# A change to a kernel

A Trainium2 kernel in raw Bass. Each change is traced through the code before it is run; then its result is given, and at the end why.

## The inputs

The reference program's inputs, by name, type and shape:

~~~text
x: float32 [100000, 128]
src: int32 [50000]
dst: int32 [50000]
edge_attr_64: float32 [50000, 64]
edge_type_64: int32 [50000]
edge_weight: float32 [50000]
L0_gnn_weight: float32 [128, 128]
L0_gnn_weight_edge: float32 [64, 128]
L0_gnn_bias: float32 [128]
L1_gnn_W: float32 [2, 128, 64]
L1_gnn_b: float32 [2, 64]
L1_gnn_fc: float32 [2, 64, 1]
L1_gnn_bf: float32 [2]
L1_gnn_a_src: float32 [2, 64]
L1_gnn_a_dst: float32 [2, 64]
L2_gnn_W_self: float32 [128, 128]
L2_gnn_b_self: float32 [128]
L2_gnn_W_msg: float32 [128, 128]
L2_gnn_b_msg: float32 [128]
L2_gnn_rel_emb: float32 [64, 128]
L2_gnn_gamma: float32 [128]
L2_gnn_beta: float32 [128]
L3_gnn_Wq: float32 [128, 128]
L3_gnn_bq: float32 [128]
L3_gnn_Wk: float32 [128, 128]
L3_gnn_bk: float32 [128]
L3_gnn_Wv: float32 [128, 128]
L3_gnn_bv: float32 [128]
L3_gnn_Wd: float32 [8, 1]
L3_gnn_bd: float32 [8]
L3_gnn_Wo: float32 [128, 128]
L3_gnn_bo: float32 [128]
~~~

## The kernel

This version passes the check below. Parts that the changes do not touch are left out, as marked.

~~~python
import numpy as np
from contextlib import ExitStack
import concourse.bass as bass
from concourse import mybir
F32 = mybir.dt.float32
I32 = mybir.dt.int32
BF16 = mybir.dt.bfloat16
ALU = mybir.AluOpType
ACT = mybir.ActivationFunctionType
AX = mybir.AxisListType
P = 128
N = 100000
E = 50000
C = 128
D = 64
HEADS = 8
HD = C // HEADS
U = 8
NB = -(-E // (P * U))
T = NB * U
EP = P * T
FULL = E // T
REST = E - FULL * T
SKIP = 1 << 20
BIG = 1e30
EPS = 1e-5
LO = 512
HI = 256
ALPHA = 0.2
FLAGS = 5
CONT, FIRST, RSQRT, RDEG, TYPE = range(FLAGS)
SLICE_PARTS, SLICES = 80, 50
# ... lines 33 to 43 stand in the diff
    body(Step(0, 0))
    body(Step(0, 1))
    pairs_end = (blocks - 3) // 2
    with eng.Fori(1, pairs_end) as k:
        body(Step(k, 0))
        body(Step(k, 1))
    for blk in range(2 * pairs_end, blocks + lag):
# ... lines 51 to 62 stand in the diff
def settle(eng, sem):
    eng.sem_inc(sem, 1)
class Chain:
    def __init__(self, sem, per):
        self.sem, self.per = sem, per
    def at(self, step):
        self.base, self.n = step.blk * self.per, 0
    def base_of(self, step):
        return step.blk * self.per
    def done(self, instruction):
        instruction.then_inc(self.sem, 1)
        self.n += 1
        assert self.n <= self.per
        return self.base + self.n
    def end(self, step):
        return (step.blk + 1) * self.per
class Line:
    def __init__(self, eng, sem):
        self.eng, self.sem, self.n = eng, sem, 0
# ... lines 82 to 85 left out
def middle(vector, n):
    return vector.unsqueeze(1).to_broadcast([vector.shape[0], n, vector.shape[1]])
# ... lines 88 to 105 left out
class Phase:
    def __init__(self, K, name):
        self.K, self.name = K, name
# ... lines 109 to 120 left out
    def sem(self, name):
        self.sems.append(self.K.nc.alloc_semaphore(f"{self.name}_{name}"))
        return self.sems[-1]
    def block(self):
        return self.stack.enter_context(self.K.nc.Block())
def declare(K):
    K.X = dram(K, "node_states", (N + EP, C))
    K.HOP = dram(K, "hop1_rows", (N, D))
    K.AGG = dram(K, "relation_rows", (N, C))
# ... lines 130 to 187 left out
def setup_tables(K):
    nc, A = K.nc, K.A
    with Phase(K, "setup") as ph:
# ... lines 191 to 222 left out
        def _(pool):
            pool.memset(K.ones[:, :], 1.0).then_inc(consts, 1)
            pool.memset(K.eps[:, :], EPS).then_inc(consts, 1)
            pool.iota(K.iota64[:, :], pattern=[[1, D]], base=0, channel_multiplier=0,
                      allow_small_or_imprecise_dtypes=True).then_inc(consts, 1)
            pool.wait_ge(consts, 1)
            for target, compare, step in ((K.ident, ALU.is_equal, 1), (K.below, ALU.is_gt, 1),
                                          (K.above, ALU.is_gt, -1)):
                pool.affine_select(out=target[:, :], in_=K.ones[:, :], compare_op=compare, fill=0.0,
                                   base=0, pattern=[[step, P]], channel_multiplier=-step).then_inc(consts, 1)
# ... lines 233 to 238 left out
        def _(pe):
            pe.wait_ge(consts, 6)
            pe.wait_ge(weights_loaded, 16 * 11)
            for n, (source, rows, _) in enumerate(turns):
                wait(pe, copied, n)
                pe.transpose(pT[:, 0:rows], source[0:rows, :], K.ident[0:rows, 0:rows]).then_inc(pe_step, 1)
# ... lines 245 to 248 left out
        def _(dve):
            line = Line(dve, dve_step)
            for n, (_, rows, target) in enumerate(turns):
                dve.wait_ge(pe_step, n + 1)
                dve.tensor_copy(target, pT[:, 0:rows]).then_inc(copied, 1)
            for n, (_, _, target) in enumerate(products):
                dve.wait_ge(pe_step, len(turns) + n + 1)
                dve.tensor_copy(target[:, :], pT[0:D, 0:C]).then_inc(copied, 1)
# ... lines 257 to 259 left out
            for a, target in ((K.vec["L1_gnn_a_dst"], K.w1[:, 2 * D:2 * D + 2]),
                              (K.vec["L1_gnn_a_src"], K.w1r[:, :])):
                line(dve.tensor_tensor(prod[:, :], K.w1[:, 0:C], a[:, :], ALU.mult))
                line(dve.tensor_reduce(target, prod[:, :].rearrange("p (h d) -> p h d", h=2), AX.X, ALU.add))
            b1, fc, bf = K.vec["L1_gnn_b"], K.vec["L1_gnn_fc"], K.vec["L1_gnn_bf"]
            line(dve.tensor_tensor(t1[:, :], b1[:, :], fc[:, :], ALU.mult))
            line(dve.tensor_reduce(t3[:, :], t1[:, :].rearrange("p (h d) -> p h d", h=2), AX.X, ALU.add))
# ... lines 267 to 278 left out
def sort_by_dst(K):
    nc = K.nc
    with Phase(K, "check") as ph:
# ... lines 282 to 294 left out
        def _(dve):
# ... lines 296 to 298 left out
            dve.tensor_reduce(fall_count[:, :], falls[:, :], AX.X, ALU.add).then_inc(counted, 1)
# ... lines 300 to 305 left out
def load_payload(sp, payload, table):
    return sp.dma_start(payload[:, :, :].rearrange("p t c -> p (t c)"),
                        bass.AP(table.tensor, 0, [[T * 4, P], [1, (T + 2) * 4]]))
def gather_features(K):
    nc = K.nc
    with Phase(K, "features") as ph:
# ... lines 312 to 314 left out
        rows = ph.sb("rows", [P, 2, U, D])
        loaded, numbered, settled = ph.sem("loaded"), ph.sem("numbered"), ph.sem("settled")
        index_in, gathered, stored = ([ph.sem(f"{n}{i}") for i in range(2)] for n in ("index_in", "gathered", "stored"))
# ... lines 318 to 329 left out
        def _(pool):
            def step(b):
                wait(pool, index_in[b.par], 16 * (b.k + 1))
                wait(pool, stored[b.par], 16 * b.k)
                settle(pool, settled)
                gather_rows(pool, K.A["edge_attr_64"], index, b.par, rows, gathered)
            sweep(pool, step)
        @block.sync
        def _(sp):
            load_payload(sp, payload, K.BY_DST).then_inc(loaded, 16)
            sp.wait_ge(numbered, 1)
            def step(b):
# ... lines 342 to 344 left out
                sp.dma_start(K.EDGE.rearrange("(p t) d -> p t d", p=P)[:, bass.ds(b.blk * U, U), :],
                             rows[:, b.par, :, :]).then_inc(stored[b.par], 16)
            sweep(sp, step)
            for i in range(2):
                sp.wait_ge(stored[i], 16 * uses(NB, i))
def sort_edges(K, name, key, target):
# ... lines 351 to 355 left out
    with Phase(K, name) as ph:
        load = [ph.sb(f"load{n}", [P, T, 4], I32) for n in range(2)]
# ... lines 358 to 382 left out
        before = ph.ps("before", [P, LO])
# ... lines 384 to 393 left out
        def _(sp):
            if by_src:
                sp.wait_ge(pads_set, 2)
                with nc.allow_non_contiguous_dma(reason="four fields of an edge side by side"):
                    for n, name in enumerate(("src", "dst", "edge_type_64", "edge_weight")):
                        a = A[name].bitcast(I32) if name == "edge_weight" else A[name]
                        sp.dma_start(load[0][0:FULL, :, n:n + 1],
# ... lines 401 to 404 left out
                body = K.BY_DST[1:EP + 1, :].rearrange("(p t) c -> p (t c)", p=P)
                sp.dma_start(body, load[0][:, :, :].rearrange("p t c -> p (t c)")).then_inc(by_dst, 16)
# ... lines 407 to 409 left out
            else:
                sp.dma_start(load[0][:, :, :].rearrange("p t c -> p (t c)"),
                             target[1:EP + 1, :].rearrange("(p t) c -> p (t c)", p=P)).then_inc(loaded, 16)
# ... lines 413 to 419 left out
        def _(act):
# ... lines 421 to 426 left out
            X, FEATURES, HOP, AGG = flat(K.X[0:N, :]), flat(K.EDGE[0:E, :]), flat(K.HOP[:, :]), flat(K.AGG[:, :])
            spare = K.X[N:N + EP, :].rearrange("(p t) d -> p (t d)", p=P)
            def copies(blk):
                act.dma_start(cut(X, blk), cut(x, blk)).then_inc(tables_set, 16)
# ... lines 431 to 438 left out
            def fill_step(b):
                wait(act, passes[1]["places"], 2 * b.blk)
                fills(b.blk)
                act.dma_start(spare[:, bass.ds(b.blk * U * C, U * C)], zeros[:, 0:U * C]).then_inc(tables_set, 16)
# ... lines 443 to 450 left out
        def _(pool):
            if by_src:
                pool.memset(zeros[:, :], 0.0).then_inc(filled, 1)
                pool.tensor_copy(fill[:, :, :], middle(K.vec["L2_gnn_b_self"][:, :], 25)).then_inc(filled, 1)
                pool.memset(edge_row[:, :], -1).then_inc(pads_set, 1)
                pool.memset(load[0][:, :, :], 0).then_inc(consts, 1)
                pool.wait_ge(consts, 1)
                pool.memset(load[0][:, :, 0:2], N).then_inc(pads_set, 1)
            else:
                pool.wait_ge(loaded, 16)
                pool.iota(load[0][:, :, 3], pattern=[[1, T]], base=0, channel_multiplier=T).then_inc(consts, 1)
# ... lines 462 to 469 left out
            pool.affine_select(out=tri[:, :], in_=K.ones[:, :], compare_op=ALU.is_ge, fill=0.0,
                               base=0, pattern=[[1, P]], channel_multiplier=-1).then_inc(consts, 1)
# ... lines 472 to 484 left out
        def _(dve):
# ... lines 486 to 488 left out
            for n, (width, op, amount) in enumerate(((LO, ALU.bitwise_and, LO - 1),
                                                     (HI, ALU.logical_shift_right, 9))):
                sems, source = passes[n], load[n]
# ... lines 492 to 507 left out
                dve.wait_ge(sems["before"], 1)
                line(dve.tensor_copy(begins[:, 0:width], before[:, 0:width]))
                dve.sem_inc(sems["copied"], 1)
                dve.wait_ge(sems["before"], 2)
# ... lines 512 to 565 left out
        def _(pe):
            pe.wait_ge(consts, 8)
            for n, width in enumerate((LO, HI)):
# ... lines 569 to 582 left out
                    .then_inc(sems["before"], 1)
                pe.wait_ge(sems["copied"], 2)
                pe.matmul(before[:, 0:width], K.ones[:, :], counts[:, 0:width], start=True, stop=True)\
                    .then_inc(sems["before"], 1)
                pe.wait_ge(sems["begun"], 1)
                def sums(b):
                    for u in range(U):
                        wait(pe, sems["ranked"], b.blk * U + u - 3)
                        wait(pe, sems["hot"], b.blk * U + u + 1)
                        settle(pe, pe_settled)
                        bank = running[:, u % 4, 0:width]
                        mine = ident[:, bass.ds(b.blk * 2 + u // GROUP, 1)].to_broadcast([P, P])
                        pe.matmul(bank, mine, begins_hi[:, 0:width], start=True, stop=False)
                        pe.matmul(bank, mine, begins_lo[:, 0:width], start=False, stop=False)
                        for earlier in range(u // GROUP * GROUP, u):
                            pe.matmul(bank, ones[:, :], onehot[:, earlier, 0:width], start=False, stop=False)
                        pe.matmul(bank, tri[:, :], onehot[:, u, 0:width], start=False, stop=True)\
                            .then_inc(sems["summed"], 1)
                sweep(pe, sums)
def order_tables(K):
    nc = K.nc
    with Phase(K, "tables") as ph:
# ... lines 605 to 615 left out
        rows = ph.ps("rows", [P, 2, P])
# ... lines 617 to 638 left out
        def _(act):
            for n, (o, _, _, _) in enumerate(orders):
# ... lines 641 to 644 left out
                act.activation(deg[:, :], carry[:, :], ACT.Identity, bias=begun[:, :]).then_inc(act_step, 1)
# ... lines 646 to 682 left out
                line(dve.tensor_tensor(d["add"][:, :], t1[:, :], spare[:, :], ALU.add))
# ... lines 684 to 708 left out
        last = chain.done(dve.bn_stats(bn[:, u, :], x[:, u, :]))
# ... lines 710 to 712 left out
    last = chain.done(dve.tensor_tensor(small["m2"], bn[:, 0:n, 2], bn[:, 0:n, 5], ALU.add))
    dve.wait_ge(chain.sem, last)
    last = chain.done(dve.tensor_tensor(small["sq"], small["diff"], small["diff"], ALU.mult))
# ... lines 716 to 718 left out
    last = chain.done(dve.reciprocal(small["rstd"], small["std"]))
# ... lines 720 to 723 left out
def stage_index(sp, buffer, source, b, sem):
    sp.dma_start(buffer[:, b.par, :], source[:, bass.ds(b.blk * U, U)]).then_inc(sem[b.par], 16)
def gather_rows(pool, table, index, par, rows, sem):
    for u in range(U):
        pool.indirect_dma_start(rows[:, par, u, :], None, table,
                                bass.IndirectOffsetOnAxis(ap=index[:, par, u:u + 1], axis=0)).then_inc(sem[par], 16)
def scatter_rows(pool, table, index, par, rows, sem, accumulate=False):
    for u in range(U):
        at = bass.IndirectOffsetOnAxis(ap=index[:, par, u:u + 1], axis=0)
        put_rows(pool, table, at, rows[:, par, u, :], accumulate).then_inc(sem[par], 16)
def put_rows(pool, table, at, rows, accumulate):
    if accumulate:
        return pool.indirect_dma_start(table, at, rows, None, bounds_check=table.shape[0] - 1,
                                       oob_is_err=True, compute_op=ALU.add)
    return pool.indirect_dma_start(table, at, rows, None, bounds_check=table.shape[0] - 1, oob_is_err=False)
# ... lines 739 to 744 left out
def edge_sum_layer(K, name, relational):
    nc, A, d = K.nc, K.A, K.order["d"]
    W = C + D
    source = K.X[0:N, :] if relational else A["x"]
    w, we = (K.wmsg, K.wrel) if relational else (K.w0, K.w0e)
    bias = K.bias2 if relational else K.vec["L0_gnn_bias"]
    target, put, put_first = (K.AGG[:, :], d["put"], d["put_first"]) if relational else \
        (K.X[:, :], d["add"], d["add_first"])
    scale = RDEG if relational else RSQRT
    with Phase(K, name) as ph:
        index = ph.sb("index", [P, 2, U], I32)
        put_index = ph.sb("put_index", [P, 2, U], I32)
        rows = ph.sb("rows", [P, 2, U, C])
# ... lines 758 to 762 left out
        result = ph.sb("result", [P, 2, U, C])
        bn = ph.sb("bn", [P, U, 6])
        small = small_tiles(ph, "norm", U)
# ... lines 766 to 768 left out
        def pair(n):
            return [ph.sem(f"{n}{i}") for i in range(2)]
# ... lines 771 to 776 left out
        sums = Chain(state, 2 * U)
# ... lines 778 to 782 left out
        def _(sp):
# ... lines 784 to 788 left out
            def step(b):
                ahead = b.ago(-2)
                if not relational:
                    wait(sp, state, sums.end(b.ago(2)))
# ... lines 793 to 803 left out
        def _(pool):
# ... lines 805 to 823 left out
            put_rows(pool, target, at, result[:, 1, 0, :], not relational).then_inc(first_sem, 16)
            pool.wait_ge(first_sem, 16)
        @block.scalar
        def _(act):
            def step(b):
# ... lines 829 to 832 left out
                wait(act, state, sums.end(b.ago(2)))
# ... lines 834 to 849 left out
        def _(pe):
# ... lines 851 to 861 left out
            def step(b):
                wait(pe, state, sums.end(b))
# ... lines 864 to 884 left out
        def _(dve):
            dve.memset(states[:, 1, U - 1, :], 0.0).then_inc(cleared, 1)
            dve.memset(head[:, :], 0.0).then_inc(cleared, 1)
            def statistics(b):
                stats.at(b)
                wait(dve, gathered[b.par], 16 * U * (b.k + 1))
                if relational:
                    wait(dve, state, sums.end(b.ago(2)))
# ... lines 893 to 900 left out
            def load_flags(b):
                wait(dve, state, sums.end(b.ago(2)))
# ... lines 903 to 907 left out
            def running_sums(b):
# ... lines 909 to 916 left out
                for u in range(U):
                    before = states[:, b.par, u - 1, :] if u else states[:, 1 - b.par, U - 1, :]
                    message = messages[:, b.par, u, :]
                    wait(dve, state, sums.base + 2 * u - 1)
# ... lines 921 to 923 left out
                    wait(dve, state, sums.base + 2 * u)
# ... lines 925 to 948 left out
            dve.wait_ge(state, sums.per * NB)
# ... lines 950 to 960 left out
def attention_inputs(K):
    nc, d = K.nc, K.order["s"]
    with Phase(K, "att_in") as ph:
        sides = ("far", "near")
        index = {s: ph.sb(f"index_{s}", [P, 2, U], I32) for s in sides}
        rows = {s: ph.sb(f"rows_{s}", [P, 2, U, C]) for s in sides}
        hidden = {s: ph.sb(f"hidden_{s}", [P, 2, U, C]) for s in sides}
# ... lines 968 to 976 left out
        def pair(n):
            return [ph.sem(f"{n}{i}") for i in range(2)]
        index_in, gathered, stored = pair("index_in"), pair("gathered"), pair("stored")
# ... lines 980 to 987 left out
        def _(sp):
# ... lines 989 to 999 left out
            def store(b):
                wait(sp, out, outs.end(b))
                for i, table in enumerate((K.H0, K.H1)):
                    sp.dma_start(table.rearrange("(p t) d -> p t d", p=P)[:, bass.ds(b.blk * U, U), :],
                                 heads[:, b.par, i, :, :]).then_inc(stored[b.par], 16)
            sweep(sp, step, lag=1)
            for i in range(2):
                sp.wait_ge(stored[i], 32 * uses(NB, i))
# ... lines 1008 to 1061 left out
        def _(dve):
# ... lines 1063 to 1073 left out
            def results(b):
                outs.at(b)
                wait(dve, mixed, 2 * (b.blk + 1))
                wait(dve, stored[b.par], 32 * b.k)
# ... lines 1078 to 1097 left out
def attention_weights(K):
    nc, d = K.nc, K.order["s"]
    with Phase(K, "att_w") as ph:
# ... lines 1101 to 1108 left out
        rows = ph.ps("rows", [P, 2, P])
        sums_ps = ph.ps("sums", [P, 2])
# ... lines 1111 to 1116 left out
        def _(pe):
            for n, (_, op) in enumerate(rounds):
                pe.wait_ge(ends_ready, n + 1)
                if op == "max":
                    pe.matmul(rows[:, 0, :], K.ones[:, :], diag[:, 0, :], start=True, stop=True)
                    pe.matmul(rows[:, 1, :], K.ones[:, :], diag[:, 1, :], start=True, stop=True)\
# ... lines 1123 to 1133 left out
        def _(dve):
# ... lines 1135 to 1138 left out
            for target, source in ((cut, cont[:, :]), (back_cut, back[:, :]), (first_cut, first[:, :]),
                                   (last_cut, d["last_seg"][:, :]), (later_cut, d["to_later"][:, :]),
                                   (earlier_cut, d["from_earlier"][:, :])):
                line(dve.tensor_scalar(target[:, :], source, BIG, -BIG, ALU.mult, ALU.add))
# ... lines 1143 to 1152 left out
            def segment_total(values, op):
# ... lines 1154 to 1168 left out
                if op == "max":
                    for m, (mask, target, edge_cut) in enumerate(((earlier_cut, in1, first_cut),
                                                                  (later_cut, in2, last_cut))):
                        line(dve.tensor_tensor(t2[:, :], mask[:, :], rows[:, m, :], ALU.add))
                        line(dve.tensor_reduce(target[:, :], t2[:, :], AX.X, ALU.max))
                        line(dve.tensor_scalar(t1[:, :], edge_cut[:, :], target[:, :], None, ALU.add))
# ... lines 1175 to 1194 left out
def running(dve, chain, b, states, messages, flags, head):
    chain.at(b)
    for u in range(U):
        before = states[:, b.par, u - 1, :] if u else states[:, 1 - b.par, U - 1, :]
        message = messages[:, b.par, u, :]
        wait(dve, chain.sem, chain.base + 2 * u - 1)
        chain.done(dve.scalar_tensor_tensor(states[:, b.par, u, :], before, flags[:, b.par, u, CONT:CONT + 1],
                                            message, ALU.mult, ALU.add))
        wait(dve, chain.sem, chain.base + 2 * u)
        chain.done(dve.scalar_tensor_tensor(head[:, :], message, flags[:, b.par, u, FIRST:FIRST + 1],
                                            head[:, :], ALU.mult, ALU.add))
def attention_hop1(K):
    nc, d = K.nc, K.order["s"]
    with Phase(K, "hop1") as ph:
# ... lines 1209 to 1214 left out
        def pair(n):
            return [ph.sem(f"{n}{i}") for i in range(2)]
        put_in, rows_in, flags_in, sent = (pair(n) for n in ("put_in", "rows_in", "flags_in", "sent"))
# ... lines 1218 to 1220 left out
        weighed, sums = Chain(weigh, 1), Chain(state, 2 * U)
        block = ph.block()
        @block.sync
        def _(sp):
# ... lines 1225 to 1227 left out
            def step(b):
                wait(sp, state, sums.end(b.ago(2)))
                sp.dma_start(messages[:, b.par, :, :],
                             K.H1.rearrange("(p t) d -> p t d", p=P)[:, bass.ds(b.blk * U, U), :])\
                    .then_inc(rows_in[b.par], 16)
                sp.dma_start(flags[:, b.par, :, :], d["flags"][:, bass.ds(b.blk * U, U), :])\
                    .then_inc(flags_in[b.par], 16)
                if b.ago(1).within(NB):
                    put_stage(b.ago(1))
            sweep(sp, step)
            put_stage(Step(NB // 2, 0))
        @block.gpsimd
        def _(pool):
            def step(b):
                wait(pool, put_in[b.par], 16 * (b.k + 1))
                wait(pool, state, sums.end(b))
# ... lines 1244 to 1249 left out
            at = bass.IndirectOffsetOnAxis(ap=d["put_first"][:, 0:1], axis=0)
# ... lines 1251 to 1253 left out
        def _(pe):
            pe.wait_ge(state, sums.per * NB)
# ... lines 1256 to 1258 left out
        def _(dve):
            dve.memset(states[:, 1, U - 1, :], 0.0).then_inc(cleared, 1)
            dve.memset(head[:, :], 0.0).then_inc(cleared, 1)
            def step(b):
# ... lines 1263 to 1269 left out
                weighed.done(dve.tensor_tensor(m, m, inner(K.att[1][:, bass.ds(b.blk * U, U)], D), ALU.mult))
                wait(dve, weigh, weighed.end(b))
                running(dve, sums, b, states, messages, flags, head)
# ... lines 1273 to 1275 left out
            dve.wait_ge(state, sums.per * NB)
            dve.tensor_tensor(states[:, 1, 0, :], over_ps[:, :], head[:, :], ALU.add).then_inc(cleared, 1)
def attention_hop2(K):
    nc, d = K.nc, K.order["s"]
    b1, fc, bf = K.vec["L1_gnn_b"], K.vec["L1_gnn_fc"], K.vec["L1_gnn_bf"]
    with Phase(K, "hop2") as ph:
# ... lines 1282 to 1285 left out
        result = ph.sb("result", [P, 2, U, C])
# ... lines 1287 to 1293 left out
        def pair(n):
            return [ph.sem(f"{n}{i}") for i in range(2)]
        index_in, put_in, rows_in, flags_in, gathered, sent = (
            pair(n) for n in ("index_in", "put_in", "rows_in", "flags_in", "gathered", "sent"))
# ... lines 1298 to 1300 left out
        weighed, sums = Chain(weigh, 2), Chain(state, 2 * U)
# ... lines 1302 to 1305 left out
        def _(sp):
            stage_index(sp, index, d["far"], Step(0, 0), index_in)
            stage_index(sp, index, d["far"], Step(0, 1), index_in)
# ... lines 1309 to 1311 left out
            def step(b):
                wait(sp, state, sums.end(b.ago(2)))
                sp.dma_start(messages[:, b.par, :, 0:D],
                             K.H0.rearrange("(p t) d -> p t d", p=P)[:, bass.ds(b.blk * U, U), :])\
                    .then_inc(rows_in[b.par], 16)
                sp.dma_start(flags[:, b.par, :, :], d["flags"][:, bass.ds(b.blk * U, U), :])\
                    .then_inc(flags_in[b.par], 16)
                if b.ago(1).within(NB):
                    put_stage(b.ago(1))
                if b.ago(-2).within(NB):
# ... lines 1322 to 1324 left out
            put_stage(Step(NB // 2, 0))
        @block.gpsimd
        def _(pool):
            def gather(b):
                wait(pool, index_in[b.par], 16 * (b.k + 1))
                wait(pool, state, sums.end(b.ago(2)))
                settle(pool, settled)
                for u in range(U):
                    pool.indirect_dma_start(messages[:, b.par, u, D:C], None, K.HOP[:, :],
                                            bass.IndirectOffsetOnAxis(ap=index[:, b.par, u:u + 1], axis=0))\
                        .then_inc(gathered[b.par], 16)
            def step(b):
                if b.ago(-2).within(NB):
# ... lines 1338 to 1341 left out
                scatter_rows(pool, K.X[:, :], put_index, b.par, result, sent, accumulate=True)
            gather(Step(0, 0))
            gather(Step(0, 1))
# ... lines 1345 to 1348 left out
            at = bass.IndirectOffsetOnAxis(ap=d["add_first"][:, 0:1], axis=0)
            put_rows(pool, K.X[:, :], at, result[:, 1, 0, :], True).then_inc(last_sem, 16)
            pool.wait_ge(last_sem, 16)
        @block.tensor
        def _(pe):
            pe.wait_ge(state, sums.per * NB)
# ... lines 1355 to 1367 left out
        def _(dve):
            dve.memset(states[:, 1, U - 1, :], 0.0).then_inc(cleared, 1)
            dve.memset(head[:, :], 0.0).then_inc(cleared, 1)
            def message_sums(b):
# ... lines 1372 to 1378 left out
                for i in range(2):
                    m = messages[:, b.par, :, i * D:(i + 1) * D]
                    weighed.done(dve.tensor_tensor(m, m, inner(K.att[i][:, bass.ds(b.blk * U, U)], D), ALU.mult))
                wait(dve, weigh, weighed.end(b))
                running(dve, sums, b, states, messages, flags, head)
            def rows_out(step_done, sem, s, v, n, wait_gate):
# ... lines 1385 to 1387 left out
                last = step_done(dve.tensor_tensor(v, s, middle(b1[:, :], n), ALU.add))
                dve.wait_ge(sem, last)
                settle(dve, settled_dve)
                last = step_done(dve.copy_predicated(v, m, middle(b1[:, :], n)))
                dve.wait_ge(sem, last)
                last = step_done(dve.tensor_tensor(w, v, middle(fc[:, :], n), ALU.mult))
                dve.wait_ge(sem, last)
                last = step_done(dve.tensor_reduce(g.rearrange("p u h -> p (u h)"), halves(w), AX.X, ALU.add))
                dve.wait_ge(sem, last)
                step_done(dve.tensor_tensor(g, g, middle(bf[:, :], n), ALU.add))
# ... lines 1398 to 1402 left out
                last = step_done(dve.scalar_tensor_tensor(w, w, ALPHA, middle(K.c1[:, :], n),
# ... lines 1404 to 1406 left out
            def finish(b):
                posts.at(b)
                wait(dve, state, sums.end(b))
                wait(dve, sent[b.par], 16 * U * b.k)
                wait(dve, post, posts.base_of(b))
                rows_out(posts.done, post, states[:, b.par, :, :], result[:, b.par, :, :], U,
# ... lines 1413 to 1418 left out
            dve.wait_ge(sent[1], 16 * U * uses(NB, 1))
            dve.wait_ge(post, posts.per * NB)
            line = Chain(ends, 9)
            line.at(Step(0, 0))
            dve.tensor_tensor(states[:, 1, 0, :], over_ps[:, :], head[:, :], ALU.add).then_inc(cleared, 1)
            dve.wait_ge(cleared, 3)
            rows_out(line.done, ends, states[:, 1, 0:1, :], result[:, 1, 0:1, :], 1,
                     lambda: dve.wait_ge(gated, NB + 1))
NP = 125
R = 10
NODE_BLOCKS = N // (NP * R)
assert NODE_BLOCKS * NP * R == N
SPLIT = 112
def layer2_nodes(K):
    nc = K.nc
# ... lines 1434 to 1440 stand in the diff
        act_out = buf("act_out")
        offset = ph.sb("offset", [NP, C])
        half = ph.sb("half", [NP, R])
        bn = ph.sb("bn", [NP, 2, R, 6])
        small = [{k: ph.sb(f"n{i}_{k}", [NP, R])[:, :] for k in
                  ("diff", "sum", "m2", "sq", "q", "std", "rstd", "nmr")} for i in range(2)]
        turned_ps = ph.ps("turned_ps", [P, 3, 512])
# ... lines 1448 to 1454 stand in the diff
            "turned", "copied", "mixed", "ready", "settled", "joined", "scaled1", "scaled2"))
        sums1, sums2 = (Chain(ph.sem(n), R + 5) for n in ("sums1", "sums2"))
        roots1, roots2 = (Chain(ph.sem(n), 2) for n in ("roots1", "roots2"))
        outs = Chain(ph.sem("out"), 2)
        block = ph.block()
        view = lambda t: t.rearrange("(p r) d -> p r d", p=NP)
        X, AGG, OUT = view(K.X[0:N, :]), view(K.AGG[:, :]), view(K.out)
        parts = (slice(0, SPLIT), slice(SPLIT, NP))
        banks = [(m, min(4, R - 4 * m)) for m in range(3)]
# ... lines 1464 to 1486 stand in the diff
        @block.gpsimd
        def _(pool):
            pool.memset(half[:, :], -0.5).then_inc(ready, 1)
            pool.tensor_tensor(offset[:, :], K.vec["L2_gnn_beta"][0:NP, :], K.vec["L3_gnn_bo"][0:NP, :], ALU.add)\
# ... lines 1491 to 1498 stand in the diff
                wait(pool, sums.sem, sums.end(b))
                wait(pool, normed, b.blk)
                settle(pool, settled)
                last = roots.done(pool.tensor_scalar(sm["std"], sm["q"], 1.0 / C, EPS, ALU.mult, ALU.add))
# ... lines 1503 to 1525 stand in the diff
                before, older = b.ago(1), b.ago(2)
                if b.within(NODE_BLOCKS):
# ... lines 1528 to 1534 stand in the diff
                    for m, n in banks:
                        last = act.activation(act_out[:, before.par, 4 * m:4 * m + n, :],
                                              mixed_ps[0:NP, m, 0:n * C].rearrange("p (u c) -> p u c", c=C), ACT.Gelu)
                    last.then_inc(gelu, 1)
                if b.within(NODE_BLOCKS):
                    wait(act, turned, b.blk + 1)
                    wait(act, mixed, b.blk)
                    for m, n in banks:
                        last = act.activation(turned_sb[:, m, 0:n * NP], turned_ps[:, m, 0:n * NP], ACT.Copy)
# ... lines 1544 to 1550 stand in the diff
            def step(b):
                wait(pe, normed1, b.blk + 1)
                wait(pe, copied, b.blk)
                for u in range(R):
                    last = pe.transpose(turned_ps[:, u // 4, u % 4 * NP:(u % 4 + 1) * NP],
                                        hidden[:, b.par, u, :], K.ident[0:NP, 0:NP])
                last.then_inc(turned, 1)
                wait(pe, gelu, b.blk)
                wait(pe, agg_in[b.par], 32 * (b.k + 1))
                for m, n in banks:
                    pe.matmul(mixed_ps[0:NP, m, 0:n * C], K.ident[0:NP, 0:NP],
                              agg[:, b.par, 4 * m:4 * m + n, :].rearrange("p u c -> p (u c)"), start=True, stop=False)
                wait(pe, copied, b.blk + 1)
                for u in range(R):
                    last = pe.matmul(mixed_ps[0:NP, u // 4, u % 4 * C:(u % 4 + 1) * C],
                                     turned_sb[:, u // 4, u % 4 * NP:(u % 4 + 1) * NP],
                                     K.wself[:, :], start=False, stop=u % 4 == 3 or u == R - 1)
                last.then_inc(mixed, 1)
            sweep_by_4(pe, step, NODE_BLOCKS, 0)
        @block.vector
        def _(dve):
            def sums(b, c, i, rows, scaled):
                c.at(b)
                wait(dve, scaled, b.blk)
                norm_sums(dve, c, rows, R, bn[:, i, :, :], small[i])
            def scales(b, roots, i, normed, scaled):
                wait(dve, roots.sem, roots.end(b))
                wait(dve, normed, b.blk)
                sm = small[i]
                dve.scalar_tensor_tensor(sm["nmr"], sm["sum"], -0.5, sm["rstd"], ALU.mult, ALU.mult)\
                    .then_inc(scaled, 1)
            def step(b):
# ... lines 1583 to 1589 stand in the diff
                    dve.tensor_tensor(a, a, hidden[:, older.par, :, :], ALU.add).then_inc(joined, 1)
                if b.within(NODE_BLOCKS):
                    scales(b, roots1, 0, normed1, scaled1)
                if older.within(NODE_BLOCKS):
                    wait(dve, joined, older.blk + 1)
                    sums(older, sums2, 1, a, scaled2)
                if oldest.within(NODE_BLOCKS):
                    results(oldest)
                if older.within(NODE_BLOCKS):
                    scales(older, roots2, 1, normed2, scaled2)
            def results(b):
                outs.at(b)
                wait(dve, normed2, b.blk + 1)
                wait(dve, stored[b.par], 32 * b.k)
                wait(dve, based, b.blk + 1)
                r = result[:, b.par, :, :]
                last = outs.done(dve.tensor_tensor(r, act_out[:, b.par, :, :],
                                                   middle(K.vec["L2_gnn_gamma"][0:NP, :], R), ALU.mult))
                wait(dve, outs.sem, last)
                outs.done(dve.tensor_tensor(r, r, base[:, b.slot, :, :], ALU.add))
            sweep_by_4(dve, step, NODE_BLOCKS, 3)
def scores(K):
    nc, d = K.nc, K.order["s"]
    with Phase(K, "scores") as ph:
        sides = ("near", "far")
        index = {s: ph.sb(f"index_{s}", [P, 2, U], I32) for s in sides}
        rows = {s: ph.sb(f"rows_{s}", [P, 2, U, C]) for s in sides}
        plain = {s: ph.sb(f"plain_{s}", [P, U, C]) for s in sides}
        hidden = {s: ph.sb(f"hidden_{s}", [P, U, C]) for s in sides}
# ... lines 1619 to 1627 left out
        def pair(n):
            return [ph.sem(f"{n}{i}") for i in range(2)]
        index_in, gathered, v_out, row_out = pair("index_in"), pair("gathered"), pair("v_out"), pair("row_out")
# ... lines 1631 to 1638 left out
        def _(sp):
# ... lines 1640 to 1642 left out
            index_blocks(Step(0, 0))
            index_blocks(Step(0, 1))
            at = lambda table, b: table.rearrange("(p t) d -> p t d", p=P)[:, bass.ds(b.blk * U, U), :]
            def step(b):
                if b.within(NB):
                    wait(sp, gathered[b.par], 2 * 16 * U * (b.k + 1))
                    sp.dma_start(at(K.ROW, b), rows["near"][:, b.par, :, :]).then_inc(row_out[b.par], 16)
                if b.ago(-2).within(NB):
                    index_blocks(b.ago(-2))
                if b.ago(1).within(NB):
# ... lines 1653 to 1660 left out
        def _(pool):
            def step(b):
# ... lines 1663 to 1666 left out
                for s in sides:
                    gather_rows(pool, K.out, index[s], b.par, rows[s], gathered)
            sweep(pool, step)
        @block.scalar
        def _(act):
            def step(b):
# ... lines 1673 to 1677 left out
                for n, s in enumerate(sides):
                    wait(act, stat, stats.base_of(b) + 2 * SUMS + 2 * (n + 1))
                    wait(act, turned, 2 * (b.blk - 1) + n + 1)
                    for u in range(U):
                        last = act.activation(hidden[s][:, u, :], plain[s][:, u, :], ACT.Relu,
# ... lines 1683 to 1694 left out
        def _(pe):
            def step(b):
                before = outs.base_of(b.ago(1))
                for n, s in enumerate(sides):
                    wait(pe, normed, 2 * b.blk + n + 1)
                    wait(pe, copied, 2 * b.blk + n)
                    for u in range(U):
                        last = pe.transpose(turned_ps[:, u // 4, u % 4 * C:(u % 4 + 1) * C],
                                            hidden[s][:, u, :], K.ident[:, :])
# ... lines 1704 to 1719 left out
        def _(dve):
            def statistics(b):
# ... lines 1722 to 1724 left out
                for s in sides:
                    last = stats.done(dve.tensor_tensor(plain[s][:, :, :], rows[s][:, b.par, :, :],
                                                        middle(K.vec["L3_gnn_bo"][:, :], U), ALU.subtract))
# ... lines 1728 to 1732 left out
            def products(b):
                outs.at(b)
                kv = kv_ps[:, :, :].rearrange("p m (g c) -> p (m g) c", g=2)
                bias = lambda n: middle(K.vec[n][:, :], U)
                wait(dve, mixed, 2 * b.blk + 1)
                wait(dve, out, outs.base)
# ... lines 1739 to 1746 left out
                outs.done(dve.tensor_tensor(K.mean_diff[:, bass.ds(b.blk * U, U)], row_sums[:, b.par, 1, :],
                                            row_sums[:, b.par, 0, :], ALU.subtract))
                wait(dve, out, outs.base + 2)
# ... lines 1750 to 1752 left out
                outs.done(dve.tensor_reduce(
                    K.score[:, bass.ds(b.blk * U, U), :].rearrange("p u h -> p (u h)"),
                    q_sb[:, :, :].rearrange("p u (h e) -> p (u h) e", e=HD), AX.X, ALU.add))
            def step(b):
                if b.within(NB):
                    statistics(b)
                if b.ago(1).within(NB):
                    products(b.ago(1))
            sweep(dve, step, lag=1)
def score_softmax(K):
    nc, d = K.nc, K.order["s"]
    with Phase(K, "softmax") as ph:
# ... lines 1765 to 1789 left out
        def _(dve):
# ... lines 1791 to 1795 left out
            line(dve.tensor_tensor(t1[:, :, :], inner(K.mean_diff[:, :], HEADS), middle(K.vec["L3_gnn_Wd"][:, :], T),
                                   ALU.mult))
            line(dve.tensor_tensor(sc, sc, t1[:, :, :], ALU.add))
            line(dve.tensor_tensor(sc, sc, middle(K.vec["L3_gnn_bd"][:, :], T), ALU.add))
            line(dve.tensor_scalar(cut[:, :], d["real"][:, :], BIG, -BIG, ALU.mult, ALU.add))
            line(dve.tensor_tensor(sc, sc, inner(cut[:, :], HEADS), ALU.add))
            dve.tensor_reduce(top[:, :], by_head(sc), AX.X, ALU.max).then_inc(ready, 1)
            dve.wait_ge(pe_step, 1)
            line(dve.tensor_reduce(top8[:, :], turned_ps[:, :], AX.X, ALU.max))
# ... lines 1805 to 1807 left out
            dve.tensor_tensor(sc, sc, middle(top[:, :], T), ALU.subtract).then_inc(ready, 1)
            dve.wait_ge(act_step, 1)
            dve.tensor_reduce(total[:, :], by_head(sc), AX.X, ALU.add).then_inc(ready, 1)
            dve.wait_ge(pe_step, 3)
            line(dve.reciprocal(total[:, :], sum_ps[:, :]))
            line(dve.tensor_tensor(sc, sc, middle(total[:, :], T), ALU.mult))
def layer3(K):
    nc, d = K.nc, K.order["s"]
    with Phase(K, "layer3") as ph:
# ... lines 1817 to 1821 left out
        result = ph.sb("result", [P, 2, U, C])
# ... lines 1823 to 1828 left out
        def pair(n):
            return [ph.sem(f"{n}{i}") for i in range(2)]
        put_in, rows_in, flags_in, own_in, sent = (pair(n) for n in ("put_in", "rows_in", "flags_in", "own_in", "sent"))
# ... lines 1832 to 1834 left out
        weighed, sums, posts = Chain(weigh, 1), Chain(state, 2 * U), Chain(post, 2)
        block = ph.block()
        @block.sync
        def _(sp):
            at = lambda table, b: table.rearrange("(p t) d -> p t d", p=P)[:, bass.ds(b.blk * U, U), :]
# ... lines 1840 to 1843 left out
            def step(b):
                wait(sp, state, sums.end(b.ago(2)))
                sp.dma_start(messages[:, b.par, :, :], at(K.V, b)).then_inc(rows_in[b.par], 16)
                sp.dma_start(flags[:, b.par, :, :], d["flags"][:, bass.ds(b.blk * U, U), :])\
# ... lines 1848 to 1850 left out
                if b.ago(1).within(NB):
                    put_stage(b.ago(1))
            sweep(sp, step)
            put_stage(Step(NB // 2, 0))
        @block.gpsimd
        def _(pool):
            def step(b):
# ... lines 1858 to 1860 left out
                scatter_rows(pool, K.out, put_index, b.par, result, sent)
# ... lines 1862 to 1865 left out
            at = bass.IndirectOffsetOnAxis(ap=d["put_first"][:, 0:1], axis=0)
            put_rows(pool, K.out, at, result[:, 1, 0, :], False).then_inc(last_sem, 16)
# ... lines 1868 to 1881 left out
        def _(pe):
            tile_at = lambda t, u: t[:, u // 4, u % 4 * C:(u % 4 + 1) * C]
            def step(b):
                wait(pe, state, sums.end(b))
# ... lines 1886 to 1904 left out
        def _(dve):
            dve.memset(states[:, 1, U - 1, :], 0.0).then_inc(cleared, 1)
            dve.memset(head[:, :], 0.0).then_inc(cleared, 1)
            def message_sums(b):
# ... lines 1909 to 1915 left out
                share = K.score[:, bass.ds(b.blk * U, U), :].rearrange("p u h -> p (u h)")
                weighed.done(dve.tensor_tensor(m, m, inner(share, HD), ALU.mult))
                wait(dve, weigh, weighed.end(b))
                running(dve, sums, b, states, messages, flags, head)
            def finish(b):
# ... lines 1921 to 1924 left out
                for m in range(2):
                    part = slice(4 * m, 4 * m + 4)
                    posts.done(dve.tensor_tensor(result[:, b.par, part, :],
# ... lines 1928 to 1938 left out
            dve.wait_ge(state, sums.per * NB)
            dve.tensor_tensor(states[:, 1, 0, :], over_ps[:, :], head[:, :], ALU.add).then_inc(cleared, 1)
            dve.wait_ge(mixed, NB + 1)
            dve.tensor_tensor(result[:, 1, 0, :], mixed_ps[:, 0, 0:C], own_first[:, :], ALU.add).then_inc(cleared, 1)
_OUT = ("out_0", (N, C))
def kernel(**inputs):
# ... lines 1945 to 1948 left out
    for name, value in inputs.items():
        a = np.ascontiguousarray(value)
        arrays[f"in_{name}"] = a
        A[name] = nc.dram_tensor(f"in_{name}", a.shape, mybir.dt.from_np(a.dtype), kind="ExternalInput").ap()
# ... lines 1953 to 1956 left out
~~~

## The check

Each version is built for the chip and then run in the instruction-level simulator with its race detector on. The run must end, and the outputs must be finite and agree with the reference within bounds. A version can fail by a data race, a semaphore race, a deadlock, NaN or inf, wrong values, a read of memory that it has not written, or a refusal by the build. The simulator fills memory that was never written with NaN and refuses most reads of bytes that still belong to an earlier tile.

## Change 1, to the kernel above

~~~diff
--- before.py
+++ after.py
@@ -33,11 +33,15 @@
 assert NB == SLICES - 1
 assert NB % 2 == 1 and FULL == P - 1
 class Step:
-    def __init__(self, k, par, slot=None):
-        self.k, self.par, self.blk, self.slot = k, par, 2 * k + par, slot
+    def __init__(self, k, par, quad=None, slot=None):
+        self.k, self.par, self.blk = k, par, 2 * k + par
+        self.quad, self.slot = quad, slot
     def ago(self, n):
         at = self.par - n
-        return Step(self.k + at // 2, at % 2, None if self.slot is None else (self.slot - n) % 4)
+        if self.slot is None:
+            return Step(self.k + at // 2, at % 2)
+        slot = self.slot - n
+        return Step(self.k + at // 2, at % 2, self.quad + slot // 4, slot % 4)
     def within(self, blocks):
         return not isinstance(self.blk, int) or 0 <= self.blk < blocks
 def sweep(eng, body, blocks=NB, lag=0):
@@ -51,12 +55,12 @@
         body(Step(blk // 2, blk % 2))
 def sweep_by_4(eng, body, blocks, lag):
     for blk in range(4):
-        body(Step(blk // 2, blk % 2, blk))
+        body(Step(blk // 2, blk % 2, 0, blk))
     with eng.Fori(1, blocks // 4 - 1) as k:
         for slot in range(4):
-            body(Step(2 * k + slot // 2, slot % 2, slot))
+            body(Step(2 * k + slot // 2, slot % 2, k, slot))
     for blk in range(blocks // 4 * 4 - 4, blocks + lag):
-        body(Step(blk // 2, blk % 2, blk % 4))
+        body(Step(blk // 2, blk % 2, blk // 4, blk % 4))
 def wait(eng, sem, value):
     if not isinstance(value, int) or value > 0:
         eng.wait_ge(sem, value)
@@ -1434,7 +1438,7 @@
     with Phase(K, "nodes") as ph:
         def buf(n, parities=2):
             return ph.sb(n, [NP, parities, R, C])
-        x, agg, result = buf("x"), buf("agg"), buf("result")
+        x, agg, result = buf("x", 4), buf("agg"), buf("result")
         base = buf("base", 4)
         hidden = buf("hidden")
         turned_sb = ph.sb("turned_sb", [P, 3, 512])
@@ -1448,7 +1452,7 @@
         mixed_ps = ph.ps("mixed_ps", [P, 3, 512])
         def pair(n):
             return [ph.sem(f"{n}{i}") for i in range(2)]
-        x_in, agg_in, stored = pair("x_in"), pair("agg_in"), pair("stored")
+        x_in, agg_in, stored = [ph.sem(f"x_in{i}") for i in range(4)], pair("agg_in"), pair("stored")
         added, based, gelu, normed1, normed2 = (ph.sem(n) for n in (
             "added", "based", "gelu", "normed1", "normed2"))
         turned, copied, mixed, ready, settled, joined, scaled1, scaled2 = (ph.sem(n) for n in (
@@ -1464,23 +1468,26 @@
         @block.sync
         def _(sp):
             def step(b):
+                if b.ago(-1).within(NODE_BLOCKS):
+                    load_x(b.ago(-1))
                 if b.within(NODE_BLOCKS):
-                    load(b)
+                    load_agg(b)
                 if b.ago(4).within(NODE_BLOCKS):
                     store(b.ago(4))
-            def load(b):
-                rows = bass.ds(b.blk * R, R)
-                wait(sp, normed1, b.blk - 1)
-                wait(sp, based, b.blk - 1)
+            def load_x(b):
+                wait(sp, normed1, b.blk - 3)
+                wait(sp, based, b.blk - 3)
                 for p in parts:
-                    sp.dma_start(x[p, b.par, :, :], X[p, rows, :]).then_inc(x_in[b.par], 16)
+                    sp.dma_start(x[p, b.slot, :, :], X[p, bass.ds(b.blk * R, R), :]).then_inc(x_in[b.slot], 16)
+            def load_agg(b):
                 wait(sp, mixed, b.blk - 1)
                 for p in parts:
-                    sp.dma_start(agg[p, b.par, :, :], AGG[p, rows, :]).then_inc(agg_in[b.par], 16)
+                    sp.dma_start(agg[p, b.par, :, :], AGG[p, bass.ds(b.blk * R, R), :]).then_inc(agg_in[b.par], 16)
             def store(b):
                 wait(sp, outs.sem, outs.end(b))
                 for p in parts:
                     sp.dma_start(OUT[p, bass.ds(b.blk * R, R), :], result[p, b.par, :, :]).then_inc(stored[b.par], 16)
+            load_x(Step(0, 0, 0, 0))
             sweep_by_4(sp, step, NODE_BLOCKS, 4)
             for i in range(2):
                 sp.wait_ge(stored[i], 32 * uses(NODE_BLOCKS, i))
@@ -1491,8 +1498,8 @@
                 .then_inc(ready, 1)
             pool.wait_ge(ready, 2)
             def x_stage(b):
-                wait(pool, x_in[b.par], 32 * (b.k + 1))
-                xb = x[:, b.par, :, :]
+                wait(pool, x_in[b.slot], 32 * (b.quad + 1))
+                xb = x[:, b.slot, :, :]
                 pool.tensor_tensor(xb, xb, middle(K.x2_less_x[0:NP, :], R), ALU.add).then_inc(added, 1)
             def root(b, sums, roots, sm, normed):
                 roots.at(b)
@@ -1503,23 +1510,24 @@
                 wait(pool, roots.sem, last)
                 roots.done(pool.tensor_tensor(sm["rstd"], sm["std"], half[:, :], ALU.pow))
             def step(b):
-                after, older = b.ago(-1), b.ago(2)
+                after, older = b.ago(-2), b.ago(2)
                 if b.within(NODE_BLOCKS):
                     root(b, sums1, roots1, small[0], normed1)
                     wait(pool, outs.sem, outs.end(b.ago(4)))
-                    pool.tensor_tensor(base[:, b.slot, :, :], x[:, b.par, :, :], middle(offset[:, :], R), ALU.add)\
+                    pool.tensor_tensor(base[:, b.slot, :, :], x[:, b.slot, :, :], middle(offset[:, :], R), ALU.add)\
                         .then_inc(based, 1)
                 if older.within(NODE_BLOCKS):
                     root(older, sums2, roots2, small[1], normed2)
                 if after.within(NODE_BLOCKS):
                     x_stage(after)
-            x_stage(Step(0, 0))
+            x_stage(Step(0, 0, 0, 0))
+            x_stage(Step(0, 1, 0, 1))
             sweep_by_4(pool, step, NODE_BLOCKS, 2)
         @block.scalar
         def _(act):
-            def norm(b, i, source, target, func):
+            def norm(i, source, target, func):
                 for u in range(R):
-                    last = act.activation(target[:, b.par, u, :], source[:, b.par, u, :], func,
+                    last = act.activation(target[:, u, :], source[:, u, :], func,
                                           bias=small[i]["nmr"][:, u:u + 1], scale=small[i]["rstd"][:, u:u + 1])
                 return last
             def step(b):
@@ -1528,7 +1536,7 @@
                     wait(act, scaled1, b.blk + 1)
                     wait(act, joined, b.blk - 1)
                     wait(act, turned, b.blk - 1)
-                    norm(b, 0, x, hidden, ACT.Relu).then_inc(normed1, 1)
+                    norm(0, x[:, b.slot, :, :], hidden[:, b.par, :, :], ACT.Relu).then_inc(normed1, 1)
                 if before.within(NODE_BLOCKS):
                     wait(act, mixed, before.blk + 1)
                     wait(act, outs.sem, outs.base_of(before.ago(2)) + 1)
@@ -1544,7 +1552,7 @@
                     last.then_inc(copied, 1)
                 if older.within(NODE_BLOCKS):
                     wait(act, scaled2, older.blk + 1)
-                    norm(older, 1, act_out, act_out, ACT.Identity).then_inc(normed2, 1)
+                    norm(1, act_out[:, older.par, :, :], act_out[:, older.par, :, :], ACT.Identity).then_inc(normed2, 1)
             sweep_by_4(act, step, NODE_BLOCKS, 2)
         @block.tensor
         def _(pe):
@@ -1583,7 +1591,7 @@
                 older, oldest = b.ago(2), b.ago(3)
                 if b.within(NODE_BLOCKS):
                     wait(dve, added, b.blk + 1)
-                    sums(b, sums1, 0, x[:, b.par, :, :], scaled1)
+                    sums(b, sums1, 0, x[:, b.slot, :, :], scaled1)
                 if older.within(NODE_BLOCKS):
                     wait(dve, gelu, older.blk + 1)
                     a = act_out[:, older.par, :, :]
~~~

### Trace

1. The hunks in order:
   - `Step` gains `quad`, the third positional argument; `slot` becomes the fourth. `ago` carries `quad + slot // 4`.
   - `sweep_by_4` passes 0, the loop variable or `blk // 4` as `quad`.
   - `x` goes from two to four buffers, [125, 4, 10, 128] fp32. `x_in` goes from two to four semaphores.
   - SP splits `load` into `load_x`, one block ahead and by slot, and `load_agg`, by parity. One `load_x` precedes the sweep.
   - Pool's `x_stage` runs two blocks ahead and waits on `x_in[b.slot]`. `base` is read from `x` by slot. Two stages precede the sweep.
   - ACT's `norm` takes sliced operands, and DVE's `sums` reads `x` by slot.

2. Is every positional `Step` call still right? Calls with a third argument appear in `sweep_by_4`, in `ago` and in the new preludes, and all pass four. `Step(0, 0)` elsewhere leaves `slot` None, and `ago` then returns the two-argument form. `blk` is computed as before.

3. NODE_BLOCKS is 100000 / 1250 = 80. The prologue is blocks 0 to 3, the `Fori` has k = 1 to 18 for blocks 4 to 75, and the tail starts at 76. `ago(-1)` from block 3 gives k = 2, par 0, quad 0 + 4 // 4 = 1, slot 0, which is block 4. In the loop, `ago(-2)` from slot 2 gives quad k + 1, slot 0, block 4k + 4. `ago(4)` from slot 1 gives quad k - 1, slot 1. Hence blk = 4·quad + slot holds throughout. In the loop `within` is always true for symbolic blocks; the farthest look-ahead is 75 + 2 = 77 and the farthest look-back is 4 - 4 = 0, both real blocks.

4. Are all blocks loaded and staged exactly once? SP loads 0 in the prelude, then n + 1 at step n; step 78 loads 79, and step 79 finds 80 outside. Pool stages 0 and 1, then n + 2 at step n; step 77 stages 79 and step 78 stages nothing. `load_agg` runs at 0 to 79 and `store` at steps 4 to 83 (lag 4). The counts agree.

5. Does `x_in` count correctly? `load_x` has two DMAs of 16 over `parts`, so 32 per use of a slot. Pool waits `32 * (b.quad + 1)`: block 0 waits 32 on slot 0, block 4 waits 64, block 79 waits 640 on slot 3. Could the next use of a slot help meet an earlier wait? Block m's load waits `normed1 >= m - 3`, meaning block m - 4 is normalised. That follows `scaled1`, `roots1`, `sums1`, `added` and so the pool wait on `x_in` for m - 4. The two uses cannot mix, which matters because the Trainium skill's DMA page warns that two DMAs in flight on one semaphore can fill each other's count.

6. Can `load_x` overwrite live data? Block 4 into slot 0 waits `normed1 >= 1` and `based >= 1`. Readers and writers of block 0 in `x` are:
   - the pool add in place, completed before `added`;
   - DVE's statistics, completed before Pool's `sums.end(b)` wait and thus before `normed1`;
   - ACT's `norm`, which increments `normed1` on its last activation;
   - Pool's `base`, which increments `based`.

   All four are closed by `wait(sp, normed1, b.blk - 3)` and `wait(sp, based, b.blk - 3)`. For block 40 the values are 37, meaning blocks 0 to 36 are finished, which is the previous owner of slot 0. For block 79 they are 76, covering block 75. Blocks 0 to 3 get values of at most 0, and `wait` skips them for first-use slots.

7. Does `base` read an unfinished `x_stage` now that another stage lies between? `root(b, sums1, ...)` precedes it and waits `sums1.end(b)`, which DVE reaches only after `wait(dve, added, b.blk + 1)`. With `added` counted by Pool alone, being a block ahead only makes it larger; value b + 1 still means stages 0 to b ended. The Trainium skill says consecutive Pool instructions are not a barrier between cores. The reader and writer here also cover the same partitions, and the semaphore chain orders them.

8. Was the old normed or based wait also guarding the agg load? `agg[:, b.par]` is read only by PE's identity matmuls in the printed code. `load_agg` retains `wait(sp, mixed, b.blk - 1)`, so block b - 2's last matmul has finished. PE waits `agg_in` before that, so that parity count cannot mix either. `hidden` and `act_out` keep their own waits in ACT and DVE. `store` keeps its wait for `outs.end(b)`.

9. Can the longer look-ahead deadlock? Pool step b ends on `x_in` for b + 2, issued first at SP step b + 1. SP must have passed step b:
   - `load_x(b + 1)` needs blocks up to b - 3.
   - `load_agg(b)` needs `mixed` of b - 2, from PE step b - 2. That needs ACT's `normed1` and `copied` of b - 2 and `gelu` of b - 3, all reached by ACT step b - 2.
   - `store(b - 4)` needs DVE `results(b - 4)` in DVE step b - 1. That step needs `roots1(b - 1)` from Pool step b - 1, `gelu(b - 3)` and `normed2(b - 4)`, the last from ACT step b - 2.

   Then `load_x(b + 2)` needs `normed1` and `based` of b - 2. Nothing needs Pool to be past step b.

10. First trips by hand: SP loads x0, x1, agg0, x2, agg1, x3 without a positive wait, then agg2 waits `mixed >= 1`. Pool stages x0 and x1, does root 0 and base 0, and stages x2; step 1 stages x3. `mixed` of block 0 needs DVE step 0 and Pool's root 0, both available. Pool step 2 wants x4, which needs agg2 issued (`mixed` 1) and `normed1`, `based` at 1. Those are reached by then. At the end, ACT step 81, Pool step 81 and DVE step 82 have no load to wait for.

11. Are the new operands legal? `norm(0, x[:, b.slot, :, :], hidden[:, b.par, :, :], ACT.Relu)` indexes 3-D views with `[:, u, :]`, giving the former [125, 128] operands in SBUF. Block 79's second normalisation takes `older.par` on both sides, as before. `b.slot` is always a Python integer, and `b.quad` enters only wait values, as a linear expression like `b.k`.

12. Space grows by 2 · 10 · 128 · 4 = 10240 bytes per partition. The printed buffers of the phase then come to about 90 KB. The persistent tables are in left-out lines, so a total cannot be formed; against about 208 KiB the printed part leaves ample room. Two more semaphores bring the phase to about 26.

13. No fault was found. The riskiest new access is `load_x` writing slot m % 4 while Pool and ACT run behind it; it is closed by the two `b.blk - 3` waits. Remaining doubt is the unseen persistent SBUF total. The forecast is a pass.

Verdict before the run: it passes the check (chance of passing: 91 in 100).

### Result

The version passed the check.

## Why change 1 passed

A near version failed with a semaphore race:

~~~text
SemaphoreRace: Pool (I-15004) waits for semaphore $100 nodes_x_in0 >= 32, which can be met by SP (I-14737) (incremented it to 16), SP (I-14738) (incremented it to 32) and also by SP (I-14743) (incremented it to 48), SP (I-14744) (incremented it to 64): on hardware the wait may pass after either.
~~~

From that version to this one (the hunks that bear on the fault; 4 others are left out):

~~~diff
--- before.py
+++ after.py
@@ -1449,5 +1453,5 @@
         def pair(n):
             return [ph.sem(f"{n}{i}") for i in range(2)]
-        x_in, agg_in, stored = pair("x_in"), pair("agg_in"), pair("stored")
+        x_in, agg_in, stored = [ph.sem(f"x_in{i}") for i in range(4)], pair("agg_in"), pair("stored")
         added, based, gelu, normed1, normed2 = (ph.sem(n) for n in (
             "added", "based", "gelu", "normed1", "normed2"))
@@ -1475,5 +1479,5 @@
                 wait(sp, based, b.blk - 3)
                 for p in parts:
-                    sp.dma_start(x[p, b.slot, :, :], X[p, bass.ds(b.blk * R, R), :]).then_inc(x_in[b.par], 16)
+                    sp.dma_start(x[p, b.slot, :, :], X[p, bass.ds(b.blk * R, R), :]).then_inc(x_in[b.slot], 16)
             def load_agg(b):
                 wait(sp, mixed, b.blk - 1)
@@ -1495,5 +1499,5 @@
             pool.wait_ge(ready, 2)
             def x_stage(b):
-                wait(pool, x_in[b.par], 32 * (b.k + 1))
+                wait(pool, x_in[b.slot], 32 * (b.quad + 1))
                 xb = x[:, b.slot, :, :]
                 pool.tensor_tensor(xb, xb, middle(K.x2_less_x[0:NP, :], R), ALU.add).then_inc(added, 1)
~~~

The run passed. The easiest place to break was the completion count for `x`. With four buffers, SP issues blocks 0 to 3 with no positive wait, because `wait(sp, normed1, b.blk - 3)` and its `based` twin are skipped there.

The near version counted those loads on two parity semaphores with `.then_inc(x_in[b.par], 16)`. Blocks 0 and 2 then shared `nodes_x_in0`, four DMAs that nothing orders. The message shows it: Pool's wait for 32, meant for block 0, could be met by the increments to 16 and 32 and also by those to 48 and 64, likely block 2's two parts. On the chip, partial completions of both blocks could fill the count; that harm was not run.

Here `.then_inc(x_in[b.slot], 16)` and `wait(pool, x_in[b.slot], 32 * (b.quad + 1))` give each buffer its own semaphore. Its next user is four blocks later: block 4 needs `normed1` at 1, which follows Pool's wait for block 0 through `added`, `sums1`, `roots1` and `scaled1`. So at most one load per semaphore is in flight.

The rule comes from the message and from the Trainium skill's DMA page: one semaphore per in-flight slot, not one per stream.

The trace in hindsight. The forecast was right. Step 5 decided it: it asked whether the next use of a slot could meet an earlier wait, and closed that with the `m - 3` gate and the chain back to Pool's wait. The near version's message shows the same kind of hazard, there between two slots of one parity that shared a semaphore. Recounted values hold: 32, 64 and 640 in step 5, 37 and 76 in step 6, 10240 bytes, about 90 KB and 26 semaphores in step 12.



Step 12 left the persistent SBUF total open because its lines are left out; the result shows that the build had space. Steps 6 and 7 lean on `norm_sums`, printed only in part. The pass also agrees with step 9, which found no deadlock cycle.

To carry over. When a change deepens prefetch from two to four buffers, check that the DMA completion semaphores are split per buffer too wherever nothing orders the loads, and that each reload is ordered after the earlier wait on that semaphore or after the increments which that wait counted.
